# A change to a kernel

A Trainium2 kernel in Tile for eight cores. Each change is traced through the code before it is run; then its result is given, and at the end why.

## The inputs

From the reference program:

~~~python
kernel_name = 'mk_vit_tower_cls_d1_tok_img768_r4_7d6f1a'
~~~

The reference program's inputs, by name, type and shape, before any split over the cores:

~~~text
x: bfloat16 [16, 3, 96, 96]
cls_tok: bfloat16 [1, 1, 192]
L0_tok_ln_gamma: bfloat16 [3840]
L0_tok_ln_beta: bfloat16 [3840]
L0_tok_W: bfloat16 [3840, 192]
L0_tok_b: bfloat16 [192]
L0_attn_w_q: bfloat16 [192, 192]
L0_attn_b_q: bfloat16 [192]
L0_attn_w_k: bfloat16 [192, 192]
L0_attn_b_k: bfloat16 [192]
L0_attn_w_v: bfloat16 [192, 192]
L0_attn_b_v: bfloat16 [192]
L0_attn_w_o: bfloat16 [192, 192]
L0_attn_b_o: bfloat16 [192]
L0_attn_bias_table: bfloat16 [257, 12]
L0_ffn_router_w: bfloat16 [192, 8]
L0_ffn_w_gate: bfloat16 [8, 192, 192]
L0_ffn_w_up: bfloat16 [8, 192, 192]
L0_ffn_w_down: bfloat16 [8, 192, 192]
L0_ffn_ws_gate: bfloat16 [192, 768]
L0_ffn_ws_up: bfloat16 [192, 768]
L0_ffn_ws_down: bfloat16 [768, 192]
L0_ffn_sg_w: bfloat16 [192, 1]
L0_ffn_sg_b: bfloat16 [1]
~~~

## The kernel

This version passes the check below.

~~~python
import numpy as np
import ml_dtypes
from concourse import bass, mybir
from concourse.libnrt import ArmIdentity, get_dma_mask_from_physical
BF = mybir.dt.bfloat16
F16 = mybir.dt.float16
F32 = mybir.dt.float32
AF = mybir.ActivationFunctionType
ALU = mybir.AluOpType
AX = mybir.AxisListType
EPS = 1e-5
NT = 101
PAIRS = [((0, 0), (0, 1)), ((0, -1), (0, 2)), ((-1, 0), (-1, 1)), ((1, 0), (1, 1))]
GORD = [0, 5, 6, 2, 1, 7, 3, 8, 4, 9]
def input_shard_spec():
    return {"x": (("core_a", "core_b", "hbm"), None, None, None)}
def _consts():
    c0 = np.zeros((128, 38))
    for b in range(2):
        for c in range(3):
            for i in range(6):
                p = b * 18 + c * 6 + i
                c0[p, c * 12 + b * 6 + i] = 1
                c0[p, 36] = i > 0
                c0[p, 37] = i < 5
    up = np.zeros((128, NT))
    up[0, 38] = up[1, 39] = 1
    parts = {"up": up}
    negblk = np.zeros((128, NT))
    j2bd = np.zeros((128, NT))
    j2 = np.zeros((128, 37))
    i2 = np.zeros((128, 37))
    for b in range(2):
        for q in range(37):
            for k in range(37):
                negblk[64 * b + q, 64 * b + k] = -1
            j2bd[64 * b + q, 64 * b + 36 - q] = 1
            j2[64 * b + q, 36 - q] = 1
            i2[64 * b + q, q] = 1
    parts["j2"], parts["negblk"], parts["j2bd"], parts["i2"] = j2, negblk, j2bd, i2
    patch = np.zeros(128)
    for b in range(2):
        patch[64 * b + 1 : 64 * b + 37] = 1
    sele = np.zeros((8, 12, 128))
    for j in range(6):
        for c in range(2):
            for p in range(128):
                sele[(256 * j + 2 * p + c) // 192, 2 * j + c, p] = 1
    offs, cols, o = {}, [], 0
    for k, v in parts.items():
        offs[k] = (o, v.shape[1])
        cols.append(v)
        o += v.shape[1]
    b16 = lambda a: a.astype(ml_dtypes.bfloat16)
    cf = np.stack([np.where(patch > 0, EPS, 1e-14), 1 - patch], 1).astype(np.float32)[:NT]
    return b16(c0), b16(np.concatenate(cols, axis=1)), offs, cf, b16(sele.reshape(8, 1536))
def kernel(tc, ins, outs):
    nc = tc.nc
    V, S, G, T, SP = nc.vector, nc.scalar, nc.gpsimd, nc.tensor, nc.sync
    c0_np, cb_np, offs, cf_np, se_np = _consts()
    c0_d = nc.inline_tensor(c0_np)
    cb_d = nc.inline_tensor(cb_np)
    cf_d = nc.inline_tensor(cf_np)
    se_d = nc.inline_tensor(se_np)
    I = ins
    x = I["x"]
    phys = {a.logical: a for a in (ArmIdentity(n, n=128) for n in range(128))}
    with tc.sbuf_pool(name="sb", bufs=1) as sb, tc.psum_pool(name="ps", bufs=1) as ps, tc.manual_schedule():
        def st(shape, dt, name):
            return sb.tile(shape, dt, name=name)
        def pt(shape, bank, name, dt=F32):
            return ps.tile(shape, dt, name=name, tag=f"b{bank}")
        X = st([36, 1540], BF, "X")
        XH = st([36, 2, 96], BF, "XH")
        Xb = st([128, 6, 18, 16], BF, "Xb")
        Xl = st([36, 6, 16, 16], BF, "Xl")
        Xr = st([36, 6, 16, 16], BF, "Xr")
        C0 = st([128, 38], BF, "C0")
        CB = st([128, cb_np.shape[1]], BF, "CB")
        CF = st([NT, 2], F32, "CF")
        I16 = st([128, 128], F16, "I16")
        SELE = st([8, 12, 128], BF, "SELE")
        gam = st([128, 30], BF, "gam")
        bet = st([128, 30], BF, "bet")
        W = st([128, 30, 192], BF, "W")
        Gt = st([128, 30, 130], F16, "Gt")
        raw = st([128, 24, 130], BF, "raw")
        Rb = st([2, 192], BF, "Rb")
        wn = {k: st([96, 2, 192], BF, "wn" + k) for k in "qkvo"}
        wT = {k: st([96, 2, 12, 32], BF, "wT" + k) for k in "qk"}
        wT.update({k: st([96, 2, 192], BF, "wT" + k) for k in "vo"})
        rowp = st([1, 2, 12, 32], BF, "rowp")
        rowd = st([1, 2, 192], BF, "rowd")
        ones = st([1, 128], BF, "ones")
        gap = st([1, 128], BF, "gap")
        den = st([1, 12, 17], BF, "den")
        zz = st([128, 512], BF, "zz")
        eps = st([128, 1], F32, "eps")
        wg = {k: st([96, 2, 1536], BF, "w" + k) for k in ("g", "u")}
        wsg = {k: st([96, 2, 768], BF, "ws" + k) for k in ("g", "u")}
        wd = st([128, 6, 2, 192], BF, "wd")
        wsd = st([128, 3, 2, 192], BF, "wsd")
        rw = st([96, 2, 8], BF, "rw")
        sgw = st([96, 2], BF, "sgw")
        rwc = st([96, 2, 9], BF, "rwc")
        sgb = st([1, 9], BF, "sgb")
        tab = st([NT, 37, 12], BF, "tab")
        H = st([128, 18, 128], BF, "H")
        every = st([NT, 8, 192], BF, "every")
        def C(name, p=128):
            o, n = offs[name]
            return CB[0:p, o : o + n]
        xr = x.rearrange("b c (i p) w -> (b c i) (p w)", p=16)
        Wr = I["L0_tok_W"].rearrange("(p k) d -> p k d", k=30)
        row = lambda name: I[name].rearrange("(o d) -> o d", o=1)
        half = lambda name: I[name].rearrange("(c p) d -> p c d", p=96)
        par = lambda name: I[name].rearrange("(p c) d -> p c d", c=2)
        pieces = [(0, 12), (12, 24), (24, 30)]
        V.memset(X[:, 0:1], 0.0)
        V.memset(X[:, 1537:1540], 0.0)
        V.memset(XH[:], 0.0)
        V.memset(zz[:], 0.0)
        V.memset(eps[:], EPS)
        V.memset(sgb[:], 0.0)
        V.memset(Xb[:], 0.0)
        V.memset(Gt[:, :, 38:66], 0.0)
        V.memset(Gt[:, :, 1:2], 0.0)
        V.memset(raw[:, :, 38:66], 0.0)
        V.memset(raw[:, :, 1:2], 0.0)
        V.memset(raw[:, :, 102:103], 1.0)
        SP.dma_start(out=X[:, 1:1537], in_=xr)
        G.dma_start(out=C0[:], in_=c0_d[:, :])
        SP.dma_start(out=XH[1:36, 0], in_=xr[0:35, 1440:1536])
        SP.dma_start(out=XH[0:35, 1], in_=xr[1:36, 0:96])
        S.preload_act_table_set("natural_log_exp_and_others")
        LT = st([NT, 32], F16, "LT")
        S.copy(tab[:].rearrange("p a b -> p (a b)"), zz[0:NT, 0:444])
        S.copy(rowp[:, :, :, 16:32].rearrange("p n h d -> p (n h) d"), zz[0:1, 0:384].rearrange("p (h d) -> p h d", d=16))
        for k in "qk":
            S.copy(wT[k][:, :, :, 16:32].rearrange("p n h d -> p (n h) d"), zz[0:96, 0:384].rearrange("p (h d) -> p h d", d=16))
        S.copy(LT[:], zz[0:NT, 0:32])
        G.dma_start(out=gam[:], in_=I["L0_tok_ln_gamma"].rearrange("(p k) -> p k", k=30))
        G.dma_start(out=bet[:], in_=I["L0_tok_ln_beta"].rearrange("(p k) -> p k", k=30))
        G.dma_start(out=CF[:], in_=cf_d[:, :])
        bt = I["L0_attn_bias_table"][92:129, :]
        tsrc = bass.AP(bt.tensor, bt.offset, [[12, 37], [12, 37], [1, 12]])
        SP.dma_start(out=W[:, 0:6], in_=Wr[:, 0:6])
        SP.dma_start(out=W[:, 6:15], in_=Wr[:, 6:15])
        SP.dma_start(out=W[:, 15:24], in_=Wr[:, 15:24])
        SP.dma_start(out=W[:, 24:30], in_=Wr[:, 24:30])
        SP.dma_start(out=tab[0:37], in_=tsrc)
        SP.dma_start(out=tab[64:NT], in_=tsrc)
        SP.dma_start(out=Rb[0:1], in_=row("L0_tok_b"))
        SP.dma_start(out=Rb[1:2], in_=I["cls_tok"].rearrange("a b d -> (a b) d"))
        SP.dma_start(out=CB[:], in_=cb_d[:, :])
        for n, k in enumerate("qk"):
            SP.dma_start(out=wn[k][:], in_=half("L0_attn_w_" + k))
        for n, k in enumerate("vo"):
            SP.dma_start(out=wn[k][:], in_=par("L0_attn_w_" + k))
        SP.dma_start(out=wsg["g"][:], in_=par("L0_ffn_ws_gate"))
        SP.dma_start(out=rw[:], in_=par("L0_ffn_router_w"))
        SP.dma_start(out=wsg["u"][:], in_=par("L0_ffn_ws_up"))
        SP.dma_start(out=sgb[:, 8:9], in_=row("L0_ffn_sg_b"))
        for k, n in (("g", "gate"), ("u", "up")):
            for c in range(2):
                SP.dma_start(
                    out=wg[k][:, c].rearrange("p (e h) -> p e h", h=192),
                    in_=I["L0_ffn_w_" + n].rearrange("e (p c) h -> c p e h", c=2)[c],
                )
            if k == "g":
                SP.dma_start(out=sgw[:], in_=I["L0_ffn_sg_w"].rearrange("(p c) e -> p (c e)", c=2))
                SP.dma_start(out=SELE[:], in_=se_d.rearrange("p (c m) -> p c m", m=128))
        dn = lambda a: a.rearrange("(j p c) d -> p j (c d)", p=128, c=2)
        SP.dma_start(out=wsd[:].rearrange("p j c d -> p j (c d)"), in_=dn(I["L0_ffn_ws_down"]))
        SP.dma_start(out=wd[:].rearrange("p j c d -> p j (c d)"), in_=dn(I["L0_ffn_w_down"].rearrange("e h d -> (e h) d")))
        spun = []
        def spin(bank, n, cols=512):
            t = pt([128, 512], bank, f"spin{len(spun)}")
            spun.append(t)
            for _ in range(n):
                T.matmul(t[:, 0:cols], lhsT=zz[:, 0:128], rhs=zz[:, 0:cols], start=True, stop=True)
        spin(7, 5)
        def permuted(eng, col, src):
            s = src.rearrange("p (g c) -> p g c", c=3)
            d = Gt[:, :, col].rearrange("p (g c) -> p g c", c=3)
            eng.tensor_copy(d[:, 0:2], s[:, 0:6:5])
            eng.tensor_copy(d[:, 2:3], s[:, 6:7])
            eng.tensor_copy(d[:, 3:4], s[:, 2:3])
            eng.tensor_copy(d[:, 4:6], s[:, 1:8:6])
            eng.tensor_copy(d[:, 6:8], s[:, 3:9:5])
            eng.tensor_copy(d[:, 8:10], s[:, 4:10:5])
        ident = st([128, 128], BF, "ident")
        G.memset(ident[:], 0.0)
        G.affine_select(out=ident[:], in_=ident[:], compare_op=ALU.not_equal, fill=1.0, base=0, pattern=[[-1, 128]], channel_multiplier=1)
        permuted(G, 38, gam[:])
        permuted(G, 39, bet[:])
        G.tensor_copy(I16[:], ident[:])
        for n, k in enumerate("qk"):
            G.dma_start(out=rowp[0:1, n, :, 0:16], in_=I["L0_attn_b_" + k].rearrange("(o h d) -> o h d", o=1, d=16))
        for n, k in enumerate("vo"):
            G.dma_start(out=rowd[0:1, n], in_=row("L0_attn_b_" + k))
        G.memset(ones[:], 1.0)
        G.memset(gap[:], 0.0)
        G.memset(gap[:, 37:64], 1.0)
        G.memset(den[:], 0.0)
        G.memset(den[:, :, 16:17], 1.0)
        V16 = st([NT, 12, 17], F16, "V16")
        G.memset(V16[:, :, 16:17], 1.0)
        Btbd = st([NT, NT], BF, "Btbd")
        G.memset(Btbd[:], 0.0)
        G.tensor_copy(LT[:, 7:8], CF[:, 1:2])
        win = lambda o: X[:, 1 + o : 1537 + o].rearrange("p (r j q) -> p j r q", r=16, q=16)
        for j in (0, 3):
            V.tensor_copy(Xb[0:36, j : j + 3, 1:17], win(0)[:, j : j + 3])
        for n in range(2):
            V.tensor_scalar(Xb[0:36, :, 17 * n], XH[:, n].rearrange("p (j q) -> p j q", q=16), C0[0:36, 36 + n : 37 + n], None, op0=ALU.mult)
        V.tensor_copy(Xl[:], win(-1))
        V.memset(Xl[:, 0, :, 0:1], 0.0)
        V.tensor_copy(Xr[:], win(1))
        V.memset(Xr[:, 5, :, 15:16], 0.0)
        Ga = pt([NT, NT + 1], 5, "Ga")
        Gp = pt([NT, NT + 1], 6, "Gp")
        P = pt([NT, 192], 4, "P")
        Tp = [pt([128, 2, 3, 72], n, f"T{n}") for n in range(4)]
        def windows(n):
            t = Tp[n]
            for h in (0, 3):
              for m, (dy, off) in enumerate(PAIRS[n]):
                for j in range(h, h + 3):
                    if off == -1:
                        lw = Xl[:, j].rearrange("p r q -> p (r q)")[:, 0::2]
                    elif off == 2:
                        lw = Xr[:, j].rearrange("p r q -> p (r q)")[:, 1::2]
                    else:
                        lw = Xb[:, j, 1 + dy : 17 + dy].rearrange("p r q -> p (r q)")[:, off::2]
                    T.matmul(t[:, m].rearrange("p c (bi j) -> p (c bi) j", j=6)[:, :, j], lhsT=lw, rhs=C0[0 : lw.shape[0], 0:36], start=True, stop=True)
            S.activation(patches(raw[:, 6 * n : 6 * n + 6]), t[:].rearrange("p m c (b q) -> p (m c) b q", b=2), AF.Copy)
        patches = lambda a: a[:, :, 2:130].rearrange("p k (b q) -> p k b q", b=2)[:, :, :, 0:36]
        def gmul(n, k0):
            V.tensor_tensor(
                patches(Gt[:, k0 : k0 + 6]),
                Tp[n][:].rearrange("p m c (b q) -> p (m c) b q", b=2),
                Gt[:, k0 : k0 + 6, 38].unsqueeze(2).unsqueeze(3).to_broadcast([128, 6, 2, 36]),
                op=ALU.mult,
            )
        def stats(n):
            for c in range(6):
                r = raw[:, 6 * n + c]
                T.matmul((Gp if n else Ga)[:], lhsT=r[:, 1 : NT + 1], rhs=r[:, 1 : NT + 2], start=(n in (0, 2) and c == 0), stop=(n < 2 and c == 5))
        def embed(*groups):
            for g in groups:
                for c in range(3):
                    n = 3 * GORD.index(g) + c
                    T.matmul(P[:], lhsT=Gt[:, n, 1 : NT + 1], rhs=W[:, 3 * g + c], start=(g == 0 and c == 0), stop=False)
        windows(0)
        windows(2)
        windows(3)
        stats(0)
        windows(1)
        gmul(0, 0)
        gmul(0, 6)
        gmul(2, 18)
        gmul(3, 24)
        gmul(1, 12)
        stats(2)
        stats(3)
        stats(1)
        embed(0, 2, 3, 4, 1, 5, 6, 7, 8, 9)
        mu = st([NT, 4], F32, "mu")
        scr = st([NT, NT], F32, "scr")
        e2 = st([NT, 2], F32, "e2")
        V.tensor_scalar(mu[:, 2:3], Ga[:, NT : NT + 1], 2.0 / 3840, None, op0=ALU.mult)
        V.tensor_scalar(mu[:, 3:4], Ga[:, NT : NT + 1], -2.0 / 3840, None, op0=ALU.mult)
        V.tensor_tensor_reduce(scr[:], Ga[:, 0:NT], ident[0:NT, 0:NT], 2.0 / 3840, 0.0, ALU.mult, ALU.add, e2[:, 0:1])
        V.scalar_tensor_tensor(mu[:, 0:1], Gp[:, NT : NT + 1], 1.0 / 3840, mu[:, 2:3], op0=ALU.mult, op1=ALU.add)
        V.scalar_tensor_tensor(mu[:, 1:2], Gp[:, NT : NT + 1], -1.0 / 3840, mu[:, 3:4], op0=ALU.mult, op1=ALU.add)
        V.tensor_tensor_reduce(scr[:], Gp[:, 0:NT], ident[0:NT, 0:NT], 1.0 / 3840, e2[:, 0:1], ALU.mult, ALU.add, e2[:, 1:2])
        var = st([NT, 2], F32, "var")
        V.scalar_tensor_tensor(var[:, 0:1], mu[:, 0:1], mu[:, 1:2], e2[:, 1:2], op0=ALU.mult, op1=ALU.add)
        V.tensor_scalar(var[:, 0:1], var[:, 0:1], 0.0, CF[:, 0:1], op0=ALU.max, op1=ALU.add)
        lv = st([NT, 2], F32, "lv")
        S.activation(lv[:, 0:1], var[:, 0:1], AF.Ln)
        S.activation(LT[:, 6:7], lv[:, 0:1], AF.Exp, scale=0.5)
        V.tensor_copy(LT[:, 5:6], mu[:, 1:2])
        V.tensor_tensor(var[:, 1:2], var[:, 0:1], CF[:, 1:2], op=ALU.add)
        rs = st([NT, 2], F32, "rs")
        V.tensor_scalar(rs[:, 1:2], var[:, 1:2], EPS, None, op0=ALU.mult)
        S.activation(lv[:, 1:2], var[:, 1:2], AF.Ln)
        S.activation(rs[:, 0:1], lv[:, 1:2], AF.Exp, scale=-0.5)
        def wtrans(k, bank, cp=S.copy):
            p = pt([96, 2, 2, 96], bank, "wt" + k, BF)
            for ci in range(2):
                for co in range(2):
                    T.transpose(p[:, ci, co], wn[k][:, co, ci::2], ident[0:96, 0:96])
            if k in "qk":
                cp(wT[k][:, :, :, 0:16], p[:].rearrange("p i o (h d) -> p i (o h) d", d=16))
            else:
                cp(wT[k][:].rearrange("p i (m o) -> p i m o", o=2), p[:].rearrange("p i o m -> p i m o"))
        T.matmul(P[:], lhsT=C("up", 2), rhs=Rb[:], start=False, stop=True)
        Lp = pt([32, NT], 6, "Lp", F16)
        T.transpose(Lp[:], LT[:], I16[0:NT, 0:NT])
        R = st([32, 192], F16, "R")
        S.copy(R[:], P[32:64])
        L = st([32, NT], F16, "L")
        V.tensor_copy(L[:], Lp[:])
        hu = st([NT, 192], F32, "hu")
        S.copy(hu[:], P[:])
        wtrans("q", 0)
        wtrans("k", 1)
        P2 = pt([NT, 192], 5, "P2")
        T.matmul(P2[:], lhsT=L[:], rhs=R[:], start=True, stop=True)
        tb1 = st([NT, 37], F32, "tb1")
        V.tensor_reduce(tb1[:], tab[:], AX.X, ALU.add)
        V.tensor_tensor(hu[:], hu[:], P2[:], op=ALU.add)
        lnst = {}
        def layernorm(src, name, rstd_bias, dt, mid=None):
            bs = st([NT, 6], F32, name + "bs")
            V.bn_stats(bs[:], src)
            ba = st([NT, 2], F32, name + "ba")
            V.bn_aggr(ba[:], bs[:])
            r = st([NT, 1], F32, name + "r")
            S.activation(r[:], ba[:, 1:2], AF.Ln, bias=rstd_bias)
            S.activation(r[:], r[:], AF.Exp, scale=-0.5)
            if mid:
                mid()
            xn = st([NT, 192], dt, name + "xn")
            V.tensor_scalar(xn[:], src, ba[:, 0:1], r[:], op0=ALU.subtract, op1=ALU.mult)
            lnst[name] = (ba, r)
            return xn
        def tk(t, c):
            return t[:, c].rearrange("p (b q) -> p b q", b=2)[:, :, 0:37]
        Bt2 = st([NT, 37], BF, "Bt2")
        def between():
            wtrans("v", 6, V.tensor_copy)
            wtrans("o", 7)
            V.tensor_scalar(Bt2[:], tb1[:], 1.0 / 12, None, op0=ALU.mult)
            for b in range(2):
                r = slice(64 * b, 64 * b + 37)
                V.tensor_scalar(Btbd[r, r], tb1[r], 1.0 / 12, None, op0=ALU.mult)
        spin(3, 3)
        xn = layernorm(hu[:], "l1", rs[:, 1:2], F16, between)
        qp = pt([128, 3, 74], 5, "qp")
        kp = pt([128, 3, 74], 4, "kp")
        for n, p in ((0, qp), (1, kp)):
            for g in range(3):
                T.matmul(p[:, g], lhsT=rowp[0:1, n, 4 * g : 4 * g + 4].rearrange("p h d -> p (h d)"), rhs=ones[0:1, 0:74], start=(g == 0), stop=False)
        Sp = [pt([NT, 3, 37], j, f"Sp{j}") for j in range(4)]
        bc = lambda a, n=3: a.unsqueeze(1).to_broadcast([NT, n, 37])
        for j in range(4):
            T.matmul(Sp[j][:], lhsT=Btbd[:], rhs=bc(C("j2", NT)), start=True, stop=False)
        spin(6, 1)
        tp = pt([96, 2, 128], 7, "tp", F16)
        for c in range(2):
            T.transpose(tp[:, c, 0:NT], xn[:, c::2], I16[0:NT, 0:NT])
        spin(6, 1)
        hT = st([96, 2, 128], F16, "hT")
        V.tensor_copy(hT[:, :, 0:NT], tp[:, :, 0:NT])
        for k, p in (("q", qp), ("k", kp)):
            for g in range(3):
                for c in range(2):
                    T.matmul(p[:, g], lhsT=wT[k][:, c, 4 * g : 4 * g + 4].rearrange("p h d -> p (h d)"), rhs=tk(hT, c), start=False, stop=(g == 2 and c == 1))
        qT = st([128, 3, 74], F16, "qT")
        kT = st([128, 3, 74], F16, "kT")
        S.activation(qT[:], qp[:], AF.Copy, scale=0.25)
        V.tensor_copy(kT[:], kp[:])
        vp = pt([NT, 192], 7, "vp")
        T.matmul(vp[:], lhsT=ones[0:1, 0:NT], rhs=rowd[0:1, 0], start=True, stop=False)
        for c in range(2):
            T.matmul(vp[:], lhsT=hT[:, c, 0:NT], rhs=wT["v"][:, c], start=False, stop=(c == 1))
        spin(6, 1)
        def scores(out, lhs, rhs, g, j, stop):
            for b in range(2):
                T.matmul(
                    out[j][64 * b : 64 * b + 37, g],
                    lhsT=lhs[32 * j : 32 * j + 32, g, 37 * b : 37 * b + 37],
                    rhs=rhs[32 * j : 32 * j + 32, g, 37 * b : 37 * b + 37],
                    start=False,
                    stop=stop,
                )
        for g in range(3):
            for j in range(4):
                scores(Sp, qT, kT, g, j, g == 2)
        S.copy(V16[:, :, 0:16], vp[:].rearrange("p (h d) -> p h d", d=16))
        STp = [pt([NT, 3, 37], (6, 5, 4, 7)[j], f"STp{j}") for j in range(4)]
        for j in range(4):
            T.matmul(STp[j][:], lhsT=C("j2bd", NT), rhs=bc(Bt2[:]), start=True, stop=False)
        for g in range(3):
            for j in range(4):
                scores(STp, kT, qT, g, j, False)
        spin(0, 1)
        mx = st([NT, 4, 3], F32, "mx")
        D = st([NT, 4, 3, 37], BF, "D")
        PT = st([NT, 4, 3, 37], F16, "PT")
        dmul = lambda eng, j: eng.tensor_tensor(D[:, j], bc(C("i2", NT)), mx[:, j].unsqueeze(2).to_broadcast([NT, 3, 37]), op=ALU.mult)
        for j in range(4):
            V.tensor_reduce(mx[:, j], Sp[j][:], AX.X, ALU.max)
        for j in (0, 1):
            dmul(G, j)
        for j in (2, 3):
            dmul(V, j)
        for j in (0, 2, 1, 3):
            T.matmul(STp[j][:], lhsT=C("negblk", NT), rhs=D[:, j], start=False, stop=True)
            S.activation(PT[:, j], STp[j][:], AF.Exp)
        G.memset(every[:], 0.0)
        G.memset(H[:].rearrange("p k (b q) -> p (k b) q", b=2)[:, :, 37:64], 0.0)
        dT = st([8, 128], F16, "dT")
        G.memset(dT[:], 0.0)
        G.tensor_copy(rwc[:, :, 0:8], rw[:])
        G.tensor_copy(rwc[:, :, 8], sgw[:])
        spin(1, 1)
        AV = pt([NT, 12, 17], 0, "AV")
        T.matmul(AV[:], lhsT=gap[0:1, 0:NT], rhs=den[:], start=True, stop=False)
        for n, h in enumerate([j + 4 * g for j in (0, 2, 1, 3) for g in range(3)]):
            for b in range(2):
                r = slice(64 * b, 64 * b + 37)
                T.matmul(AV[r, h], lhsT=PT[r, h % 4, h // 4], rhs=V16[r, h], start=False, stop=(n == 11))
        rden = st([NT, 12], F32, "rden")
        V.reciprocal(rden[:], AV[:, :, 16])
        ctx = st([NT, 192], F16, "ctx")
        V.tensor_tensor(ctx[:].rearrange("p (h d) -> p h d", d=16), AV[:, :, 0:16], rden[:].unsqueeze(2).to_broadcast([NT, 12, 16]), op=ALU.mult)
        op = pt([NT, 192], 1, "op")
        T.matmul(op[:], lhsT=ones[0:1, 0:NT], rhs=rowd[0:1, 1], start=True, stop=False)
        spin(3, 2)
        cp = pt([96, 2, 128], 2, "cp", F16)
        for c in range(2):
            T.transpose(cp[:, c, 0:NT], ctx[:, c::2], I16[0:NT, 0:NT])
        spin(3, 1)
        cT = st([96, 2, 128], F16, "cT")
        V.tensor_copy(cT[:, :, 0:NT], cp[:, :, 0:NT])
        for c in range(2):
            T.matmul(op[:], lhsT=cT[:, c, 0:NT], rhs=wT["o"][:, c], start=False, stop=(c == 1))
        h1 = st([NT, 192], F32, "h1")
        V.scalar_tensor_tensor(h1[:], hu[:], rs[:, 0:1], op[:], op0=ALU.mult, op1=ALU.add)
        xn2 = layernorm(h1[:], "l2", eps[0:NT], F16)
        S.preload_act_table(AF.Silu)
        xf = st([NT, 192], F32, "xf")
        V.tensor_scalar(xf[:], h1[:], lnst["l2"][0][:, 0:1], lnst["l2"][1][:], op0=ALU.subtract, op1=ALU.mult)
        spin(3, 8)
        tp2 = pt([96, 2, 128], 4, "tp2", F16)
        for c in range(2):
            T.transpose(tp2[:, c, 0:NT], xn2[:, c::2], I16[0:NT, 0:NT])
        xl = st([NT, 192], F16, "xl")
        V.tensor_tensor(xl[:], xf[:], xn2[:], op=ALU.subtract)
        h2T = st([96, 2, 128], F16, "h2T")
        V.tensor_copy(h2T[:, :, 0:NT], tp2[:, :, 0:NT])
        tp3 = pt([96, 2, 128], 7, "tp3", F16)
        for c in range(2):
            T.transpose(tp3[:, c, 0:NT], xl[:, c::2], I16[0:NT, 0:NT])
        h2l = st([96, 2, 128], F16, "h2l")
        V.tensor_copy(h2l[:, :, 0:NT], tp3[:, :, 0:NT])
        up = {}
        def proj(grp, bg, bu, k):
            if k == "g":
                up[grp] = [pt([128, 6, 74], bg, f"g{grp}"), pt([128, 6, 74], bu, f"u{grp}")]
            p = up[grp]["gu".index(k)]
            src = wsg[k] if grp == 0 else wg[k]
            for ch in range(6):
                o = (0 if grp == 0 else 768 * (grp - 1)) + 256 * (ch // 2) + ch % 2
                for c in range(2):
                    T.matmul(p[:, ch], lhsT=src[:, c, o : o + 255 : 2], rhs=tk(h2T, c), start=(c == 0), stop=(c == 1))
        sg = [st([128, 6, 74], BF, f"sg{n}") for n in range(3)]
        su = [None] + [st([128, 6, 74], BF, f"su{n}") for n in (1, 2)]
        proj(0, 5, 6, "g")
        rp = pt([NT, 9], 4, "rp")
        T.matmul(rp[:], lhsT=ones[0:1, 0:NT], rhs=sgb[:], start=True, stop=False)
        for t in (h2T, h2l):
            for c in range(2):
                T.matmul(rp[:], lhsT=t[:, c, 0:NT], rhs=rwc[:, c], start=False, stop=(t is h2l and c == 1))
        proj(0, 5, 6, "u")
        proj(1, 0, 2, "g")
        proj(1, 0, 2, "u")
        v8 = st([NT, 8], F32, "v8")
        V.max(v8[:], rp[:, 0:8])
        nb = st([NT, 1], F32, "nb")
        V.tensor_scalar(nb[:], v8[:, 0:1], v8[:, 1:2], -0.5, op0=ALU.add, op1=ALU.mult)
        mk = st([NT, 8], F32, "mk")
        V.tensor_scalar(mk[:], rp[:, 0:8], v8[:, 1:2], None, op0=ALU.is_ge)
        S.activation(sg[0][:], up[0][0][:], AF.Silu)
        t8 = st([NT, 8], F32, "t8")
        S.activation(t8[:], rp[:, 0:8], AF.Tanh, bias=nb[:])
        ta = st([NT, 1], F32, "ta")
        S.activation(ta[:], rp[:, 8:9], AF.Tanh, scale=0.5)
        Hv = lambda n: H[:, 6 * n : 6 * n + 6].rearrange("p c (b q) -> p (c b) q", b=2)[:, :, 0:37]
        v3 = lambda t: t[:].rearrange("p c (b q) -> p (c b) q", b=2)
        V.tensor_tensor(Hv(0), v3(sg[0]), v3(up[0][1]), op=ALU.mult)
        dg = st([NT, 8], F16, "dg")
        V.scalar_tensor_tensor(dg[:], t8[:], 1.0, mk[:], op0=ALU.add, op1=ALU.mult)
        dp = pt([8, NT], 7, "dp", F16)
        T.transpose(dp[:], dg[:], I16[0:NT, 0:NT])
        V.tensor_copy(dT[:, 0:NT], dp[:])
        proj(2, 3, 1, "g")
        S.activation(sg[1][:], up[1][0][:], AF.Silu)
        gbs = [st([128, 6, 74], BF, f"gbs{n}") for n in range(2)]
        def gates(n, bank):
            g = pt([128, 6, 74], bank, f"gb{n}")
            for ch in range(6):
                T.matmul(g[:, ch], lhsT=SELE[:, 6 * n + ch], rhs=dT[:].rearrange("p (b q) -> p b q", b=2)[:, :, 0:37], start=True, stop=True)
            S.copy(gbs[n][:], g[:])
        gates(0, 7)
        V.tensor_tensor(su[1][:], sg[1][:], up[1][1][:], op=ALU.mult)
        proj(2, 3, 1, "u")
        S.activation(sg[2][:], up[2][0][:], AF.Silu)
        gates(1, 4)
        al = st([NT, 2], F32, "al")
        V.tensor_scalar(al[:, 0:1], ta[:], 0.5, 0.5, op0=ALU.mult, op1=ALU.add)
        V.tensor_scalar(al[:, 1:2], ta[:], -0.25, 0.25, op0=ALU.mult, op1=ALU.add)
        V.tensor_tensor(Hv(1), v3(su[1]), v3(gbs[0]), op=ALU.mult)
        V.tensor_tensor(su[2][:], sg[2][:], up[2][1][:], op=ALU.mult)
        o1 = pt([NT, 192], 5, "o1")
        for ch in range(6):
            T.matmul(o1[:], lhsT=H[:, ch, 0:NT], rhs=wsd[:, ch // 2, ch % 2], start=(ch == 0), stop=(ch == 5))
        o2 = pt([NT, 192], 6, "o2")
        t1 = st([NT, 192], F32, "t1")
        mine = st([NT, 192], BF, "mine")
        V.tensor_tensor(Hv(2), v3(su[2]), v3(gbs[1]), op=ALU.mult)
        for ch in range(6):
            T.matmul(o2[:], lhsT=H[:, 6 + ch, 0:NT], rhs=wd[:, ch // 2, ch % 2], start=(ch == 0), stop=False)
        V.scalar_tensor_tensor(t1[:], o1[:], al[:, 0:1], h1[:], op0=ALU.mult, op1=ALU.add)
        for ch in range(6, 12):
            T.matmul(o2[:], lhsT=H[:, 6 + ch, 0:NT], rhs=wd[:, ch // 2, ch % 2], start=False, stop=(ch == 11))
        V.scalar_tensor_tensor(mine[:], o2[:], al[:, 1:2], t1[:], op0=ALU.mult, op1=ALU.add)
        ov = outs[0].rearrange("(r b) q d -> b q r d", b=2)
        SP.dma_start(out=ov[0][:, 0], in_=mine[0:37])
        S.dma_start(out=ov[1][:, 0], in_=mine[64:NT])
        with tc.collective(replica_groups=[list(range(8))], shared_outs=[every[:]], sems=2) as cc:
            recv, sent = cc.sems
            for arm in tc.SwitchCoreId([mybir.EngineType.Pool], n=128):
                r = arm.logical % 8
                base = arm.logical - r
                dst = phys[base].pa
                to = lambda k: get_dma_mask_from_physical(phys[base + k].pa.phys, dst.phys)
                if r:
                    cc.remote_dma(every[:, r], mine[:], remote_sem=recv, pid=dst.pnc, routing_id=dst.rid, dma_engine_mask=to(r), local_sem=sent)
                    cc.wait_inc(sent, bin(to(r)).count("1"), acquire=[every[:]], acquire_for_writing=[mine[:]])
                else:
                    cc.wait_entry_barrier(synchronizes=[every[:]])
                    cc.wait_inc(recv, sum(bin(to(k)).count("1") for k in range(1, 8)), acquire=[every[:]])
        SP.dma_start(out=ov[0][:, 1:8], in_=every[0:37, 1:8])
        S.dma_start(out=ov[1][:, 1:8], in_=every[64:NT, 1:8])
~~~

## The check

Each version is built for the chip and then run in the instruction-level simulator with its race detector on. The run must end, and the outputs must be finite and agree with the reference within bounds. A version can fail by a data race, a semaphore race, a deadlock, NaN or inf, wrong values, a read of memory that it has not written, or a refusal by the build. The simulator fills memory that was never written with NaN and refuses most reads of bytes that still belong to an earlier tile. Tile gives a tile its slot at its first write; tiles of one tag take their slots in the order in which the code first writes them, while other ready work may be reordered; a deadlock over slots is found when the kernel is built.

## Change 1, to the kernel above

~~~diff
--- before.py
+++ after.py
@@ -106,7 +106,7 @@
         sgb = st([1, 9], BF, "sgb")
         tab = st([NT, 37, 12], BF, "tab")
         H = st([128, 18, 128], BF, "H")
-        every = st([NT, 8, 192], BF, "every")
+        every = nc.dram_tensor("every", [8, NT * 192], BF)
         def C(name, p=128):
             o, n = offs[name]
             return CB[0:p, o : o + n]
@@ -401,7 +401,6 @@
         for j in (0, 2, 1, 3):
             T.matmul(STp[j][:], lhsT=C("negblk", NT), rhs=D[:, j], start=False, stop=True)
             S.activation(PT[:, j], STp[j][:], AF.Exp)
-        G.memset(every[:], 0.0)
         G.memset(H[:].rearrange("p k (b q) -> p (k b) q", b=2)[:, :, 37:64], 0.0)
         dT = st([8, 128], F16, "dT")
         G.memset(dT[:], 0.0)
@@ -522,7 +521,7 @@
         ov = outs[0].rearrange("(r b) q d -> b q r d", b=2)
         SP.dma_start(out=ov[0][:, 0], in_=mine[0:37])
         S.dma_start(out=ov[1][:, 0], in_=mine[64:NT])
-        with tc.collective(replica_groups=[list(range(8))], shared_outs=[every[:]], sems=2) as cc:
+        with tc.collective(replica_groups=[list(range(8))], shared_outs=[every[:, :]], sems=2) as cc:
             recv, sent = cc.sems
             for arm in tc.SwitchCoreId([mybir.EngineType.Pool], n=128):
                 r = arm.logical % 8
@@ -530,10 +529,11 @@
                 dst = phys[base].pa
                 to = lambda k: get_dma_mask_from_physical(phys[base + k].pa.phys, dst.phys)
                 if r:
-                    cc.remote_dma(every[:, r], mine[:], remote_sem=recv, pid=dst.pnc, routing_id=dst.rid, dma_engine_mask=to(r), local_sem=sent)
-                    cc.wait_inc(sent, bin(to(r)).count("1"), acquire=[every[:]], acquire_for_writing=[mine[:]])
+                    cc.remote_dma(every[r].rearrange("(p d) -> p d", d=192), mine[:], remote_sem=recv, pid=dst.pnc, routing_id=dst.rid, dma_engine_mask=to(r), local_sem=sent)
+                    cc.wait_inc(sent, bin(to(r)).count("1"), acquire=[every[:, :]], acquire_for_writing=[mine[:]])
                 else:
-                    cc.wait_entry_barrier(synchronizes=[every[:]])
-                    cc.wait_inc(recv, sum(bin(to(k)).count("1") for k in range(1, 8)), acquire=[every[:]])
-        SP.dma_start(out=ov[0][:, 1:8], in_=every[0:37, 1:8])
-        S.dma_start(out=ov[1][:, 1:8], in_=every[64:NT, 1:8])
+                    cc.wait_entry_barrier(synchronizes=[every[:, :]])
+                    cc.wait_inc(recv, sum(bin(to(k)).count("1") for k in range(1, 8)), acquire=[every[:, :]])
+        src = every[1:8].rearrange("r (p d) -> r p d", d=192)
+        src = bass.AP(src.tensor, src.offset, [[NT * 192, 7], [64 * 192, 2], [1, 37 * 192]])
+        SP.dma_start(out=outs[0][2:16].rearrange("(r b) q d -> r b (q d)", b=2), in_=src)
~~~

### Trace

1. The hunks, in order.
 - Allocation: `every` stops being an SBUF tile `[NT, 8, 192]` and becomes `nc.dram_tensor("every", [8, NT * 192], BF)`, a DRAM tensor with row index first.
 - Memset: `G.memset(every[:], 0.0)` goes; the GpSimd memsets of `H` and `dT` stay.
 - `shared_outs` names the DRAM tensor. Semaphores `recv` and `sent` stay.
 - Arms: the remote destination becomes `every[r].rearrange("(p d) -> p d", d=192)`; the acquire lists and the entry barrier name the DRAM access pattern.
 - Tail: two SBUF-to-output DMAs on SP and ScalarE become one DRAM-to-DRAM DMA on SP, through a hand-built pattern into `outs[0][2:16]`.

2. Shapes of the remote write. `mine` is `[101, 192]` bf16. `every[r]` is one row of 101*192 = 19392 elements, viewed as `[101, 192]`. For r = 1 it covers elements 19392 to 38783; for r = 4, 77568 to 96959; for r = 7, 135744 to 155135. The tensor has 8*19392 = 155136 elements, so the last write ends exactly at its end. The seven writers touch disjoint rows. The shapes agree and the writes do not overlap.

3. Does the source hold written data? `V.scalar_tensor_tensor(mine[:], o2[:], ...)` writes all 101 partitions and 192 columns before the copy. The gap partitions 37 to 63 travel as before and are skipped by the final read. That closes the source side.

4. The hand-built source pattern. `every[1:8]` starts at row 1, offset 19392. Its dimensions are `[19392, 7]`, `[64*192 = 12288, 2]`, `[1, 7104]`. For the first row, b = 0 covers relative 0 to 7103, tokens 0 to 36; b = 1 covers 12288 to 19391, tokens 64 to 100. The end 12288 + 7104 = 19392 is exactly one row. Row 4 starts at 77568. The last row starts at 135744, and its second block ends at 155135. No access leaves the tensor. The source is DRAM, so the rule about partition steps in later SBUF dimensions does not apply.

5. The destination. `outs[0][2:16]` has 14 images; `"(r b) q d -> r b (q d)"` with b = 2 gives `[7, 2, 7104]`, matching the source. The old stores put row r, block b at image 2r + b through `ov[b][:, r]`. The new one puts slot r - 1, block b at image 2 + 2(r - 1) + b, which is the same image. Images 0 and 1 still come from `mine`, and are disjoint from 2 to 15. Both sides carry the bf16 data that the former stores carried, so no new cast enters. A contiguous run is 14208 bytes, so the descriptor count is small. Indices close.

6. Semaphores. The root waits on `recv` for the sum of the mask populations over k = 1 to 7, and each sender posts through its own mask `to(r)`. Neither expression changed. Does a DRAM landing change what the count means? The Trainium skill's DMA page says each participating engine's semaphore write is strongly ordered behind that engine's data, and that the write receipt is waited for with HBM too. The full count therefore still means that all seven rows landed. The root's final DMA reads the `every` that the wait acquires.

7. Could a remote write now race with something on the root? Formerly the memset wrote `every` before the entry barrier, and the barrier kept remote data after it. The memset is gone, so the root makes no earlier local write to be overtaken. `cc.wait_entry_barrier(synchronizes=[every[:, :]])` remains. No race opens there.

8. What else did the memset provide? The final DMA stands outside the `SwitchCoreId` arms, so all eight cores execute it. On the root, rows 1 to 7 were written by peers. On core r = 1, the only local use in its arm is `cc.remote_dma(every[r]..., mine[:], ..., pid=dst.pnc, ...)`, with `dst = phys[base].pa`: the destination is the root's copy, not its own. The same holds for r = 4 and r = 7. Who writes rows 1 to 7 of the local `every` on those cores? No peer targets them, and no DMA or memset in the printed code writes them. In the passing code `G.memset(every[:], 0.0)` supplied zeros on every core; that was the only local writer.

9. Is there a line that closes this? `acquire=[every[:, :]]` on a sender orders accesses; it puts no bytes into the tensor. `nc.dram_tensor` has no initial value, unlike the `nc.inline_tensor` constants. The tail has no test for `r == 0`. So seven cores read 7*2*7104 elements of never-written DRAM and store them to their own outputs. Memory never written is filled with NaN, so the values are not harmless zeros. The suspicion follows through to a read of unwritten memory.

10. Does that read have to surface? The passing code left zeros in images 2 to 15 on the non-root cores, so a value comparison can only concern the root's output. If only that output is examined and DRAM reads are not policed, the run passes. The stated check does name reads of unwritten memory as a failure, without limiting it to SBUF. Legality of a DRAM `shared_outs` is a smaller doubt: the skill's hang page speaks of a remote DMA into HBM, so such a destination exists.

11. Weighing. Indices, counts and root ordering hold. The fault on every schedule is the unguarded tail read on seven cores, with its only initializer removed. The forecast is a failure by reading never-written memory, with NaN in an output as the neighbouring form, and a pass possible if non-root cores go unexamined.

Verdict before the run: it reads memory that it has not written, or goes out of bounds (chance of passing: 37 in 100).

### Result

The version produced NaN or inf.

~~~text
concourse.bass_interp.WorkerFailure: Worker process crashed during simulation: 3 (exit code 1), 4 (exit code 1), 8 (exit code 1)
Worker 3 raised bass_rust.NonfiniteError: every has 99456 nan elements, 100%
(The other workers' errors are in this exception's `raised`, and on stderr.)
~~~

## Trying a fix

Steps 8 and 9 found it. The 99456 NaN elements of `every` are 7*2*7104, the whole tail source (hence 100%), on Worker 3, where nothing wrote rows 1 to 7. The repair restores local zeros before the collective; DRAM needs DMAs, and `zz` holds zeros.

~~~diff
--- before.py
+++ after.py
@@ -402,4 +402,6 @@
             T.matmul(STp[j][:], lhsT=C("negblk", NT), rhs=D[:, j], start=False, stop=True)
             S.activation(PT[:, j], STp[j][:], AF.Exp)
+        for k in range(3):
+            SP.dma_start(out=every[:, :].rearrange("r (p k d) -> (r p) k d", p=16, k=3)[:, k], in_=zz[:, 0:404])
         G.memset(H[:].rearrange("p k (b q) -> p (k b) q", b=2)[:, :, 37:64], 0.0)
         dT = st([8, 128], F16, "dT")
~~~

Each row splits into 16*3*404 = 19392 elements, so three DMAs cover all 8 rows and every core's tail reads zeros or peer data. The root's zeros must land before peers write; the entry barrier names `every` and should order this as it did the memset. The remaining risk is that ordering, or the tail's dependence on these writes, for a plain DRAM tensor instead of a tile. No SBUF is added. A pass is more likely than not. Chance of passing: 74 in 100.

The patched version passed the check.

The run confirms that zeros written on every core define the tail's reads, and that in the simulator they are ordered before the peers' rows; it does not test either point on a chip, where the patched version was not run. The patch cures the fault and keeps the DRAM landing and the single tail DMA. It gives up a little: three more DMAs on SP, which also fill row 0, a row that the tail does not read.

## Why change 1 failed

The rule is the stated check's: memory never written holds NaN, and a plain DMA that reads it as bf16, as the tail does, fails. It applies on each core separately, since a peer's write into the root's copy initializes nothing on the sender. Before the change, `G.memset(every[:], 0.0)` protected the same unguarded reads on every core. For the senders the zeros are placeholders; the root's result did not depend on them.

On a chip the senders would copy stale DRAM into images that the passing kernel merely fills with zeros, while the root's rows arrive as before (not run): only the checker objects.

The trace in hindsight. Steps 8 and 9 decided it and hold. The trace ranked a refused unwritten read first and NaN as its neighbour; the report is a nonfinite error, by the same cause. Step 10 left open which cores are examined; the result shows that DRAM reads are checked, and that more workers than a single root raised errors. The crash came during simulation, so it does not show which cores' outputs are compared. The patched version keeps the DRAM destination and the hand-built pattern, so step 10's doubt about a DRAM `shared_outs` also closes for the simulator.

To carry over. When a gather buffer moves from a memset SBUF tile to a DRAM tensor, check on every core, not just the receiving root, who writes each row that code after the core switch reads.
